# Transformer layer: rotary grouped-query attention plus top-two routed expert feed-forward

A Trainium2 kernel in raw Bass, and a series of changes to it. Each change is traced through the code, then its result is given.

The kernel normalises `x`, projects queries, keys, values and router logits, applies the rotary tables, routes each token to two experts, and then runs the expert slots and the attention groups. Five queues run side by side: sync and scalar start most DMAs, Pool fills constants, multiplies by the sine table and scatters and gathers rows, and the tensor, vector and scalar queues compute. Most working buffers come in pairs indexed by parity, and PSUM is divided into eight half-banks of 512 columns. Every order between queues is a hand-counted semaphore: a producer increments it on completion and a consumer waits for a count that is fixed or worked out from the loop indices. The opening score-maximum pass runs before the experts, and each later group's maxima are interleaved with the previous group's attention products.

## The inputs

The reference program's inputs, by name, type and shape:

~~~text
L0_attn_x: float32 [2, 1024, 256]
L0_attn_W_q: float32 [256, 256]
L0_attn_W_k: float32 [256, 64]
L0_attn_W_v: float32 [256, 64]
L0_attn_W_o: float32 [256, 256]
L0_ffn_Wr: float32 [256, 8]
L0_ffn_Wg: float32 [8, 256, 256]
L0_ffn_Wu: float32 [8, 256, 256]
L0_ffn_Wd: float32 [8, 256, 256]
~~~

## The kernel

This version passes the check below. Parts that the changes do not touch are left out, as marked.

~~~python
import math
from contextlib import ExitStack
import numpy as np
import concourse.bass as bass
from concourse import mybir
F32 = mybir.dt.float32
F32R = mybir.dt.float32r
I32 = mybir.dt.int32
U32 = mybir.dt.uint32
ALU = mybir.AluOpType
ACT = mybir.ActivationFunctionType
X_AXIS = mybir.AxisListType.X
P = 128
HD = 16
LN_EPS = 1e-5
CLAMP = 7.0
FAR = 3.0e38
def build(nc, x, w_q, w_k, w_v, w_o, w_r, w_g, w_u, w_d, cos_t, sin_t, out):
    B, S, D = x.shape
    C = D // P
    NH = w_q.shape[1] // HD
    KV = w_k.shape[1] // HD
    R = NH // KV
    E, _, F = w_g.shape
    NT = B * S // P
    ST_T = S // P
    G = B * KV
    HALF = S // 2
    KT = S // P
    QT = HALF // P
    TB = 4
    STACK = 4 * HD
    AUG = STACK + 2
    SLOTS = 2 * NT + E
    NA = R * QT * 2
# ... lines 36 to 39 left out
    q_hl = nc.dram_tensor("q_hl", [B, NH, 2 * HD, S], F32, kind="Internal").ap()
    k_st = nc.dram_tensor("k_st", [B, KV, STACK, S], F32, kind="Internal").ap()
    rows_in = nc.dram_tensor("rows_in", [SLOTS * P, D], F32, kind="Internal").ap()
    rows_out = nc.dram_tensor("rows_out", [SLOTS * P, D], F32, kind="Internal").ap()
    with ExitStack() as ctx:
        def sb(name, shape, dt=F32):
            return ctx.enter_context(nc.sbuf_tensor(name, shape, dt))
        def sem(name):
            return ctx.enter_context(nc.semaphore(name))
# ... lines 49 to 98 left out
        def in_spare(n, width):
            return spare[:, n * width:(n + 1) * width]
# ... lines 101 to 122 left out
        bank = [ctx.enter_context(nc.psum_tensor(f"bank{i}", [P, 1024], F32)) for i in range(4)]
        def half_bank(i):
            return bank[i // 2][:, 512 * (i % 2):512 * (i % 2) + 512]
# ... lines 126 to 160 left out
        rope_done = sem("rope_done")
        hi_ready = sem("hi_ready")
        lo_ready = sem("lo_ready")
        qk_stored = [sem(f"qk_stored{m}") for m in range(3)]
        route = sem("route")
        choices_ready = sem("choices_ready")
        counts_ready = sem("counts_ready")
        diff_ready = sem("diff_ready")
        gate_exp = sem("gate_exp")
        gates_ready = sem("gates_ready")
        places_ready = sem("places_ready")
        scattered = sem("scattered")
        rows_loaded = [sem(f"rows_loaded{i}") for i in range(2)]
        xt_ready = sem("xt_ready")
        rows_t_ready = sem("rows_t_ready")
        gu_ready = sem("gu_ready")
        silu_ready = sem("silu_ready")
        clip_done = sem("clip_done")
        act_ready = sem("act_ready")
        ht_ready = sem("ht_ready")
        act_t_ready = sem("act_t_ready")
        y_ready = sem("y_ready")
        y_copied = sem("y_copied")
        y_stored = [sem(f"y_stored{i}") for i in range(2)]
        qa_loaded = [sem(f"qa_loaded{h}") for h in range(2)]
        qb_loaded = [sem(f"qb_loaded{h}") for h in range(2)]
        ka_loaded = [sem(f"ka_loaded{p}") for p in range(2)]
        kb_loaded = [sem(f"kb_loaded{p}") for p in range(2)]
        v_staged = sem("v_staged")
        mx_scored = sem("mx_scored")
        mx_taken = sem("mx_taken")
        neg_mx_ready = sem("neg_mx_ready")
        mt_ready = sem("mt_ready")
        m_hi_ready = sem("m_hi_ready")
        m_ready = sem("m_ready")
        st_ready = sem("st_ready")
# ... lines 197 to 206 left out
        wo_ready = sem("wo_ready")
        fin_ready = sem("fin_ready")
        stored = [sem(f"stored{i}") for i in range(2)]
        block = ctx.enter_context(nc.Block())
        @block.sync
        def _(sp):
            def load_x(b, h):
                t0 = b * ST_T + h * TB
                sp.dma_start(xs[:, t0:t0 + TB, :], xt[:, t0:t0 + TB, :]).then_inc(x_loaded[h], 16)
# ... lines 216 to 239 left out
            def load_q(dst, done, g, h):
                b, kv = g // KV, g % KV
                src = q_hl[b].rearrange("(r k) d q -> k d r q", k=KV)[kv][:, :, h * HALF:(h + 1) * HALF]
                for j in range(2):
                    sp.dma_start(dst[h][2 * HD * j:2 * HD * (j + 1), :, :].bitcast(F32), src).then_inc(done[h], 16)
            def load_k(dst, done, g, p):
                sp.dma_start(dst[p][0:STACK, :].bitcast(F32), k_st[g // KV, g % KV]).then_inc(done[p], 16)
            def load_m(h):
                for row, part in ((STACK, m_hi), (STACK + 1, m_lo)):
                    sp.dma_start(qb[h][row:row + 1, :, :].rearrange("o r (t c) -> o (r t) c", c=P).bitcast(F32),
                                 part[h][:, :].bitcast(F32)).then_inc(qb_loaded[h], 16)
            for m in range(3):
                sp.wait_ge(qk_stored[m], (32, 32, 64)[m] * 2 * B)
            load_k(ka, ka_loaded, 0, 0)
            for h in range(2):
                load_q(qa, qa_loaded, 0, h)
            load_k(ka, ka_loaded, 1, 1)
            load_k(kb, kb_loaded, 0, 0)
            for h in range(2):
                load_q(qb, qb_loaded, 0, h)
                sp.wait_ge(mx_scored, NA * (h + 1))
                load_q(qa, qa_loaded, 1, h)
                sp.wait_ge(m_ready, h + 1)
                load_m(h)
            def load_rows(t, i):
                sp.dma_start(rows[i][:, :], rows_in[bass.ts(t, P), :]).then_inc(rows_loaded[i], 16)
            def store_rows(t, i):
                sp.wait_ge(y_copied, t + 1)
                sp.dma_start(rows_out[bass.ts(t, P), :], y_s[i][:, :]).then_inc(y_stored[i], 16)
            sp.wait_ge(scattered, 16 * 2 * NT)
            load_rows(0, 0)
            load_rows(1, 1)
            with sp.Fori(0, SLOTS // 2 - 1) as j:
                for i in range(2):
                    sp.wait_ge(xt_ready, 2 * j + i + 1)
                    load_rows(2 * j + i + 2, i)
                    store_rows(2 * j + i, i)
            for i in range(2):
                store_rows(SLOTS - 2 + i, i)
            def period(g, p, last):
                if not last:
                    sp.wait_ge(mx_scored, 2 * NA * (g + 1))
                    load_k(ka, ka_loaded, g + 2, p)
                sp.wait_ge(st_ready, 2 * KT * 2 * g + 1)
                load_k(kb, kb_loaded, g + 1, 1 - p)
                for h in range(2):
                    u = 2 * g + h
                    if not last:
                        sp.wait_ge(mx_scored, NA * (u + 3))
                        load_q(qa, qa_loaded, g + 2, h)
                    sp.wait_ge(st_ready, 2 * KT * (u + 1))
                    load_q(qb, qb_loaded, g + 1, h)
                    sp.wait_ge(m_ready, u + 3)
                    load_m(h)
            with sp.Fori(0, G // 2 - 1) as j:
                for p in range(2):
                    period(2 * j + p, p, False)
            period(G - 2, 0, True)
            def store(t, i):
                sp.wait_ge(fin_ready, t + 1)
                sp.dma_start(out_t[:, t, :], fin[i][:, :]).then_inc(stored[i], 16)
            with sp.Fori(0, NT // 2) as j:
                for i in range(2):
                    store(2 * j + i, i)
            for i in range(2):
                sp.wait_ge(stored[i], 16 * NT // 2)
        @block.gpsimd
        def _(pool):
            pool.memset(zeros[:, :], 0.0).then_inc(pool_made, 1)
            pool.memset(ident[:, :], 0.0).then_inc(pool_made, 1)
            pool.memset(earlier[:, :], 1.0).then_inc(pool_made, 1)
            pool.memset(ones[:, :], 1.0).then_inc(pool_made, 1)
            pool.memset(wo_s[:, :, :], 0.0).then_inc(pool_made, 1)
            pool.wait_ge(pool_made, 5)
            pool.affine_select(out=ident[:, :], in_=ident[:, :], compare_op=ALU.not_equal, fill=1.0,
                               base=0, pattern=[[-1, P]], channel_multiplier=1).then_inc(pool_made, 1)
            pool.affine_select(out=earlier[:, :], in_=earlier[:, :], compare_op=ALU.is_gt, fill=0.0,
                               base=0, pattern=[[1, P]], channel_multiplier=-1).then_inc(pool_made, 1)
            pool.memset(eps[:, :], LN_EPS).then_inc(pool_made, 1)
            pool.iota(expert_no[:, :, :], pattern=[[0, 2 * NT], [1, E]], base=0, channel_multiplier=0,
                      allow_small_or_imprecise_dtypes=True).then_inc(pool_made, 1)
            pool.iota(limit[:, :, :], pattern=[[0, E], [P, NT]], base=0, channel_multiplier=0,
                      allow_small_or_imprecise_dtypes=True).then_inc(pool_made, 1)
            pool.iota(slot_no[:, :, :], pattern=[[1, SLOTS], [0, E]], base=0, channel_multiplier=0,
                      allow_small_or_imprecise_dtypes=True).then_inc(pool_made, 1)
            for p in range(2):
                pool.memset(v_st[p][:, :, HD + 1:], 0.0).then_inc(pool_made, 1)
                pool.memset(v_st[p][:, :, HD:HD + 1], 1.0).then_inc(pool_made, 1)
            pool.wait_ge(pool_made, 15)
            for n, q in enumerate(qa + qb):
                pool.memset(q[STACK:P, :, :].bitcast(F32), 0.0).then_inc(stacks_padded, 1)
                pool.wait_ge(stacks_padded, n + 1)
            pool.sem_inc(o_t_free, 2)
            for b in range(B):
                for h in range(2):
                    k = 2 * b + h
                    for m in range(3):
                        rows_m = (P, P, KV * HD)[m]
                        pool.wait_ge(swapped, 3 * k + m + 1)
                        pool.tensor_tensor(rope_b[m][0:rows_m, :], rope_b[m][0:rows_m, :],
                                           sin_s[0:rows_m, h * HALF:(h + 1) * HALF], ALU.mult).then_inc(sin_done, 1)
            pool.wait_ge(places_ready, 1)
            pool.wait_ge(rows_zeroed, 16)
            for n in range(2 * NT):
                pool.indirect_dma_start(
                    out=rows_in[:, :], out_offset=bass.IndirectOffsetOnAxis(ap=place_i[:, n:n + 1], axis=0),
                    in_=xn[:, n % NT, :], in_offset=None).then_inc(scattered, 16)
            def stage_v(g, p):
                pool.tensor_copy(v_st[p][:, :, 0:HD],
                                 v_all[:, (g // KV) * ST_T:(g // KV + 1) * ST_T, (g % KV) * HD:(g % KV + 1) * HD]).then_inc(v_staged, 1)
# ... lines 350 to 353 left out
            for i in range(2):
                pool.wait_ge(y_stored[i], 16 * SLOTS // 2)
            def mix_tile(t):
                for k in range(2):
                    pool.indirect_dma_start(
                        out=y_got[k][:, :], out_offset=None, in_=rows_out[:, :],
                        in_offset=bass.IndirectOffsetOnAxis(ap=place_i[:, k * NT + t:k * NT + t + 1], axis=0)
                    ).then_inc(y_gathered, 16)
# ... lines 362 to 370 left out
            for g in range(G):
                for t in range(g * NT // G, (g + 1) * NT // G):
                    mix_tile(t)
                for h in range(2):
                    u = 2 * g + h
                    pool.wait_ge(attn_ready, u + 1)
                    q0 = (g // KV) * S + h * HALF
                    pool.tensor_copy(attn_t[:, g % KV, q0:q0 + HALF], o_t[h]).then_inc(o_t_free, 1)
                if g < G - 2:
                    pool.wait_ge(products_done, 2 * KT * (g + 1))
                    stage_v(g + 2, g % 2)
            pool.engine_nop().then_inc(mixed, 1) if False else None
        @block.scalar
        def _(act):
            for c in range(C):
                rows_c = slice(c * P, (c + 1) * P)
                act.dma_start(wqk[:, c, 0:NH * HD], w_q[rows_c, :]).then_inc(small_loaded, 16)
                act.dma_start(wqk[:, c, NH * HD:], w_k[rows_c, :]).then_inc(small_loaded, 16)
                act.dma_start(wvr[:, c, 0:KV * HD], w_v[rows_c, :]).then_inc(small_loaded, 16)
                act.dma_start(wvr[:, c, KV * HD:], w_r[rows_c, :]).then_inc(small_loaded, 16)
            act.dma_start(cos_s[:, :], cos_t).then_inc(small_loaded, 16)
            act.dma_start(sin_s[:, :], sin_t).then_inc(small_loaded, 16)
            act.wait_ge(pool_made, 8)
            for r in range(R):
                act.dma_start(wo_s[32 * r:32 * r + HD, :, :],
                              w_o.rearrange("(r k d) n -> r d k n", r=R, d=HD)[r]).then_inc(wo_loaded, 16)
            act.dma_start(rows_in.rearrange("(t p) d -> p t d", p=P),
                          zeros[:, :].unsqueeze(1).to_broadcast([P, SLOTS, D])).then_inc(rows_zeroed, 16)
            def copy_columns(k):
                for c in range(C):
                    act.wait_ge(tr_ready, C * k + c + 1)
                    if k >= 2:
                        act.wait_ge(pj_ready, 3 * (k - 1))
                    act.activation(xn_t[k % 2][:, c, :], tr_ps[c], ACT.Copy).then_inc(xn_t_ready, 1)
            for k in range(2 * B):
# ... lines 406 to 423 left out
            act.activation(gate_t[:, 1, :], gate_t[:, 0, :], ACT.Exp).then_inc(gate_exp, 1)
            def expert(t, i, first, last):
                if not first:
                    act.wait_ge(ht_ready, t)
                    act.activation(act_t[1 - i][:, :, :].rearrange("p c n -> p (c n)"), ht_ps[1 - i][:, 0:F],
                                   ACT.Copy).then_inc(act_t_ready, 1)
                if not last:
                    act.wait_ge(xt_ready, t + 2)
                    act.activation(rows_t[1 - i][:, :, :].rearrange("p c n -> p (c n)"), xt_ps[1 - i][:, 0:D],
                                   ACT.Copy).then_inc(rows_t_ready, 1)
                act.wait_ge(gu_ready, t + 1)
                act.activation(act_g[i][:, :], gu_ps[i][:, 0:F], ACT.Silu).then_inc(silu_ready, 1)
            act.wait_ge(xt_ready, 1)
            act.activation(rows_t[0][:, :, :].rearrange("p c n -> p (c n)"), xt_ps[0][:, 0:D],
                           ACT.Copy).then_inc(rows_t_ready, 1)
# ... lines 439 to 444 left out
            expert(SLOTS - 1, 1, False, True)
            act.wait_ge(ht_ready, SLOTS)
            act.activation(act_t[1][:, :, :].rearrange("p c n -> p (c n)"), ht_ps[1][:, 0:F],
                           ACT.Copy).then_inc(act_t_ready, 1)
            def exps(u, first=False):
                for kt in range(KT):
                    s = KT * u + kt
                    if not first or kt >= 2:
                        act.wait_ge(products_done, s - 1)
                    for j in range(2):
                        act.wait_ge(st_ready, 2 * s + j + 1)
                        act.activation(probs[kt % 2][:, 2 * j:2 * j + 2, :].rearrange("p r q -> p (r q)"),
                                       st_ps[j][:, :], ACT.Exp, scale=1.0 / math.sqrt(HD)).then_inc(exp_done, 1)
# ... lines 458 to 460 left out
            act.wait_ge(o_t_free, 2 * G + 2)
            def copy_attn(j, first=False):
                for i in range(2):
                    t = 2 * j + i
                    if not first:
                        act.wait_ge(wo_ready, t - 1)
                    act.activation(attn_c[i][:, :, :], attn_t[:, :, bass.ts(t, P)], ACT.Copy).then_inc(attn_copied, 1)
            copy_attn(0, True)
            with act.Fori(1, NT // 2) as j:
                copy_attn(j)
        @block.vector
        def _(dve):
            dve.sem_inc(o_free, 1)
            for p in range(2):
                nc.vector.memset(kb[p][STACK:P, :].bitcast(F32), 0.0).then_inc(vec_made, 1)
                nc.vector.memset(ka[p][STACK:P, :].bitcast(F32), 0.0).then_inc(vec_made, 1)
            dve.wait_ge(vec_made, 4)
            for p in range(2):
                nc.vector.memset(kb[p][STACK:AUG, :].bitcast(F32), 1.0).then_inc(vec_made, 1)
            for b in range(B):
                for h in range(2):
                    k = 2 * b + h
                    t0 = b * ST_T + h * TB
                    N_LN = 2
# ... lines 485 to 500 left out
            for b in range(B):
                for h in range(2):
# ... lines 503 to 505 left out
                    vr = vr_ps[:, 0:TB * (KV * HD + E)].rearrange("p (t n) -> p t n", t=TB)
                    nc.vector.tensor_copy(v_all[:, bass.ds(t0, TB), :], vr[:, :, 0:KV * HD]).then_inc(vr_taken, 1)
                    nc.vector.tensor_copy(logits[:, bass.ds(t0, TB), :], vr[:, :, KV * HD:]).then_inc(vr_taken, 1)
                    for m in range(3):
                        rows_m = (P, P, KV * HD)[m]
                        dve.wait_ge(pj_taken, 3 * k + m + 1)
                        dve.wait_ge(small_loaded, 16 * (4 * C + 2))
                        nc.vector.stream_shuffle(rope_b[m][0:rows_m, :], rope_a[m][0:rows_m, :],
                                                 [d ^ 1 for d in range(32)]).then_inc(swapped, 1)
                    for m in range(3):
                        rows_m = (P, P, KV * HD)[m]
                        dve.wait_ge(swapped, 3 * k + m + 1)
                        nc.vector.tensor_tensor(rope_a[m][0:rows_m, :], rope_a[m][0:rows_m, :],
                                                cos_s[0:rows_m, h * HALF:(h + 1) * HALF], ALU.mult).then_inc(cos_done, 1)
                    for m in range(3):
                        rows_m = (P, P, KV * HD)[m]
# ... lines 522 to 524 left out
                                                rope_b[m][0:rows_m, :], ALU.add).then_inc(rope_done, 1)
                    for m in range(3):
                        rows_m = (P, P, KV * HD)[m]
                        dve.wait_ge(hi_ready, 3 * k + m + 1)
                        dve.wait_ge(rope_done, 3 * k + m + 1)
                        nc.vector.tensor_tensor(rope_lo[m][0:rows_m, :], rope_a[m][0:rows_m, :],
                                                rope_hi[m][0:rows_m, :].bitcast(F32), ALU.subtract).then_inc(lo_ready, 1)
            n_route = [0]
            def link(ins):
                ins.then_inc(route, 1)
                n_route[0] += 1
                dve.wait_ge(route, n_route[0])
            dve.wait_ge(pool_made, 11)
            dve.wait_ge(vr_taken, 4 * B)
            numbers = expert_no[:, 0:NT, :]
            def pick(lg, k):
                link(nc.vector.tensor_reduce(top[:, k, :], lg[:, :, :], X_AXIS, ALU.max))
                link(nc.vector.tensor_tensor(cand[:, :, :], lg[:, :, :],
                                             top[:, k, :].unsqueeze(2).to_broadcast([P, NT, E]), ALU.is_ge))
                link(nc.vector.scalar_tensor_tensor(cand[:, :, :], cand[:, :, :], -float(E), numbers,
                                                    ALU.mult, ALU.add))
                link(nc.vector.tensor_reduce(choice[:, k, :], cand[:, :, :], X_AXIS, ALU.min))
                link(nc.vector.tensor_scalar(choice[:, k, :], choice[:, k, :], float(E), None, ALU.add))
                link(nc.vector.tensor_tensor(onehot[:, k, :, :], numbers,
                                             choice[:, k, :].unsqueeze(2).to_broadcast([P, NT, E]), ALU.is_equal))
# ... lines 550 to 596 left out
            def maxima(v, h, n0):
                for a in range(NA):
                    dve.wait_ge(mx_scored, n0 + a + 1)
                    nc.vector.reduce_max(mx[:, a // 2, a % 2:a % 2 + 1], mx_ps[a % 2], axis=X_AXIS).then_inc(mx_taken, 1)
                dve.wait_ge(mx_taken, n0 + NA)
                nc.vector.tensor_reduce(neg_mx[:, :], mx[:, :, :], X_AXIS, ALU.max, negate=True).then_inc(neg_mx_ready, 1)
            def split_maxima(v, h, loaded):
                dve.wait_ge(mt_ready, v + 1)
                if loaded is not None:
                    dve.wait_ge(qb_loaded[h], loaded)
                nc.vector.tensor_copy(m_hi[h][:, :], mt_ps[0:R * QT, 0:P]).then_inc(m_hi_ready, 1)
                dve.wait_ge(m_hi_ready, v + 1)
                nc.vector.tensor_tensor(m_lo[h][:, :], mt_ps[0:R * QT, 0:P], m_hi[h][:, :].bitcast(F32),
                                        ALU.subtract).then_inc(m_ready, 1)
# ... lines 611 to 613 left out
            def expert(t, i):
                dve.wait_ge(silu_ready, t + 1)
                nc.vector.tensor_scalar(act_g[i][:, :], act_g[i][:, :], CLAMP, -CLAMP, ALU.min, ALU.max).then_inc(clip_done, 1)
                dve.wait_ge(clip_done, t + 1)
                nc.vector.tensor_tensor(act_h[i][:, :], gu_ps[i][:, F:2 * F], act_g[i][:, :], ALU.mult).then_inc(act_ready, 1)
            def take_y(t, i, reused):
                dve.wait_ge(y_ready, t + 1)
                if reused is not None:
                    dve.wait_ge(y_stored[i], reused)
                nc.vector.tensor_copy(y_s[i][:, :], y_ps[i][:, 0:D]).then_inc(y_copied, 1)
            expert(0, 0)
            expert(1, 1)
# ... lines 626 to 636 left out
            def normalise(u, h):
# ... lines 638 to 644 left out
                nc.vector.tensor_tensor(n_b[:, :, :], o_b[:, :, :],
                                        rden[:, :].unsqueeze(2).to_broadcast([P, HALF // 32, 32]), ALU.mult).then_inc(norm, 1)
                dve.wait_ge(norm, 2 * u + 2)
                dve.wait_ge(o_t_free, u + 1)
                nc.vector.transpose(o_t[h], o_n[:, :]).then_inc(attn_ready, 1)
            with dve.Fori(0, G - 1) as g:
                for h in range(2):
                    u = 2 * g + h
                    maxima(u + 2, h, NA * (u + 2))
                    split_maxima(u + 2, h, 64 * (g + 1))
                    normalise(u, h)
            for h in range(2):
                normalise(2 * G - 2 + h, h)
            dve.wait_ge(mix, 4 * NT)
            def finish(j, first=False):
                for i in range(2):
                    t = 2 * j + i
                    dve.wait_ge(wo_ready, t + 1)
                    if not first:
                        dve.wait_ge(stored[i], 16 * j)
                    nc.vector.tensor_tensor(fin[i][:, :], wo_ps[i][:, 0:D], xs[:, t, :], ALU.add).then_inc(fin_ready, 1)
            finish(0, True)
            with dve.Fori(1, NT // 2) as j:
                finish(j)
        @block.tensor
        def _(pe):
            mm = nc.tensor.matmul
            pe.wait_ge(pool_made, 7)
            def columns(k):
                pe.wait_ge(xn_ready, k + 1)
                for c in range(C):
                    if k:
                        pe.wait_ge(xn_t_ready, C * (k - 1) + c + 1)
                    for j in range(TB):
                        last = nc.tensor.transpose(tr_ps[c][:, j * P:(j + 1) * P],
                                                   xn[:, k * TB + j, c * P:(c + 1) * P], ident[:, :])
                    last.then_inc(tr_ready, 1)
            NV = KV * HD + E
            columns(0)
            pe.wait_ge(small_loaded, 16 * (4 * C + 2))
            for k in range(2 * B):
                h = k % 2
                if k < 2 * B - 1:
                    columns(k + 1)
                pe.wait_ge(xn_t_ready, C * (k + 1))
                pe.wait_ge(vr_taken, 2 * k)
                for j in range(TB):
                    for c in range(C):
                        last = mm(vr_ps[:, j * NV:(j + 1) * NV], xn_t[h][:, c, j * P:(j + 1) * P], wvr[:, c, :],
                                  start=(c == 0), stop=(c == C - 1))
                last.then_inc(vr_ready, 1)
                for m in range(3):
                    rows_m = (P, P, KV * HD)[m]
                    pe.wait_ge(pj_taken, 3 * (k - 1) + m + 1 if k else 0)
                    for c in range(C):
                        last = mm(pj_ps[m][0:rows_m, :], wqk[:, c, m * P:m * P + rows_m], xn_t[h][:, c, :],
                                  start=(c == 0), stop=(c == C - 1))
                    last.then_inc(pj_ready, 1)
            pe.wait_ge(choices_ready, 1)
            hot = onehot[:, :, :, :].rearrange("p k t e -> p (k t e)")
            mm(rank_ps[:, 0:2 * NT * E], earlier[:, :], hot, start=True, stop=True)
            mm(total_ps[:, 0:2 * NT * E], ones[:, :], hot, start=True, stop=True).then_inc(counts_ready, 1)
            def turn_maxima(v):
                pe.wait_ge(neg_mx_ready, v + 1)
                nc.tensor.transpose(mt_ps[0:R * QT, 0:P], neg_mx[:, :], ident[:, :]).then_inc(mt_ready, 1)
            pe.wait_ge(vec_made, 6)
            pe.wait_ge(stacks_padded, 4)
            pe.wait_ge(ka_loaded[0], 16)
            for h in range(2):
                pe.wait_ge(qa_loaded[h], 32)
                for a in range(NA):
                    r, qt, kh = a // (2 * QT), a // 2 % QT, a % 2
                    if NA * h + a >= 2:
                        pe.wait_ge(mx_taken, NA * h + a - 1)
                    mm(mx_ps[a % 2], qa[h][:, r, qt * P:(qt + 1) * P], ka[0][:, kh * HALF:(kh + 1) * HALF],
                       start=True, stop=True).then_inc(mx_scored, 1)
                turn_maxima(h)
            def to_columns(t, i):
                for c in range(C):
                    last = nc.tensor.transpose(xt_ps[i][:, c * P:(c + 1) * P], rows[i][:, c * P:(c + 1) * P], ident[:, :])
                last.then_inc(xt_ready, 1)
            def gate_up(t, i):
                e = pe.value_load(slot_ei[0:1, bass.ds(t, 1)], min_val=0, max_val=E - 1)
                pe.wait_ge(rows_t_ready, t + 1)
                for c in range(C):
                    last = mm(gu_ps[i][:, :], rows_t[i][:, c, :], wgu[:, e, c, :], start=(c == 0), stop=(c == C - 1))
                last.then_inc(gu_ready, 1)
            def act_columns(t, i):
                pe.wait_ge(act_ready, t + 1)
                for c in range(C):
                    last = nc.tensor.transpose(ht_ps[i][:, c * P:(c + 1) * P], act_h[i][:, c * P:(c + 1) * P], ident[:, :])
                last.then_inc(ht_ready, 1)
            def down(t, i, reused):
                e = pe.value_load(slot_ei[0:1, bass.ds(t, 1)], min_val=0, max_val=E - 1)
                if reused:
                    pe.wait_ge(y_copied, t - 1)
                pe.wait_ge(act_t_ready, t + 1)
                for c in range(C):
                    last = mm(y_ps[i][:, 0:D], act_t[i][:, c, :], wdn[:, e, c, :], start=(c == 0), stop=(c == C - 1))
                last.then_inc(y_ready, 1)
            def expert(t, i, first, last, old=True):
                gate_up(t, i)
                if not first:
                    act_columns(t - 1, 1 - i)
                if not last:
                    pe.wait_ge(rows_loaded[1 - i], 16 * ((t + 1) // 2 + 1) if isinstance(t, int) else old)
                    to_columns(t + 1, 1 - i)
                if not first:
                    down(t - 1, 1 - i, not isinstance(t, int) or t >= 3)
            pe.wait_ge(places_ready, 1)
            pe.wait_ge(experts_loaded, 16 * 3 * C * E)
            pe.wait_ge(rows_loaded[0], 16)
            to_columns(0, 0)
            expert(0, 0, True, False)
# ... lines 759 to 764 left out
            expert(SLOTS - 2, 0, False, False)
            expert(SLOTS - 1, 1, False, True)
            act_columns(SLOTS - 1, 1)
            down(SLOTS - 1, 1, True)
            def score_max(h, p, a, n0):
                r, qt, kh = a // (2 * QT), a // 2 % QT, a % 2
                pe.wait_ge(mx_taken, n0 + a - 1)
                mm(mx_ps[a % 2], qa[h][:, r, qt * P:(qt + 1) * P], ka[p][:, kh * HALF:(kh + 1) * HALF],
                   start=True, stop=True).then_inc(mx_scored, 1)
            def scores(h, p, kt, s):
                for j in range(2):
                    if s is not None:
                        pe.wait_ge(exp_done, 2 * (s - 1) + j + 1)
                    for r in (2 * j, 2 * j + 1):
                        last = mm(st_ps[j][:, (r - 2 * j) * HALF:(r - 2 * j + 1) * HALF],
                                  kb[p][:, kt * P:(kt + 1) * P], qb[h][:, r, :], start=True, stop=True)
                    last.then_inc(st_ready, 1)
            def values(p, kt, s, u):
                pe.wait_ge(exp_done, 2 * (s + 1))
                if kt == 0:
                    pe.wait_ge(o_free, u + 1)
                for r in range(R):
                    last = mm(o_ps[32 * r:32 * (r + 1), :], v_st[p][:, kt, :], probs[kt % 2][:, r, :],
                              start=(kt == 0), stop=(kt == KT - 1))
                last.then_inc(products_done, 1)
            pe.wait_ge(y_copied, SLOTS)
            pe.wait_ge(kb_loaded[0], 16)
            pe.wait_ge(qb_loaded[0], 64)
            scores(0, 0, 0, None)
            def group(g, p, last):
                for h in range(2):
                    u = 2 * g + h
                    n0 = NA * (u + 2)
                    for kt in range(KT):
                        s = KT * u + kt
                        if kt < KT - 1:
                            scores(h, p, kt + 1, s + 1)
                        elif h == 0:
                            pe.wait_ge(qb_loaded[1], 64 * (g + 1))
                            scores(1, p, 0, s + 1)
                        elif not last:
                            pe.wait_ge(kb_loaded[1 - p], 16 * ((g - p) // 2 + p) + 16)
                            pe.wait_ge(qb_loaded[0], 64 * (g + 2))
                            scores(0, 1 - p, 0, s + 1)
                        if h == 0 and kt == 0:
                            pe.wait_ge(v_staged, g + 1)
                        values(p, kt, s, u)
                        if not last:
                            if kt == 0:
                                pe.wait_ge(qa_loaded[h], 32 * (g + 2))
                                if h == 0:
                                    pe.wait_ge(ka_loaded[1 - p], 16 * ((g - p) // 2 + p) + 16)
                            for a in range(NA // KT * kt, NA // KT * (kt + 1)):
                                score_max(h, 1 - p, a, n0)
                    if not last:
                        turn_maxima(u + 2)
            with pe.Fori(0, G // 2 - 1) as j:
                for p in range(2):
                    group(2 * j + p, p, False)
            group(G - 2, 0, False)
            group(G - 1, 1, True)
            pe.wait_ge(wo_loaded, 16 * R)
            def project(j, first=False):
                for i in range(2):
                    t = 2 * j + i
                    pe.wait_ge(attn_copied, t + 1)
                    if not first:
                        pe.wait_ge(fin_ready, t - 1)
                    for kv in range(KV):
                        last = mm(wo_ps[i][:, 0:D], attn_c[i][:, kv, :], wo_s[:, kv, :], start=(kv == 0), stop=(kv == KV - 1))
                    last.then_inc(wo_ready, 1)
            project(0, True)
            with pe.Fori(1, NT // 2) as j:
                project(j)
def rope_tables(seq):
    half = HD // 2
    freqs = (np.float32(1.0) / np.power(np.float32(10000.0), np.arange(half, dtype=np.float32) / np.float32(half))).astype(np.float32)
    angles = np.arange(seq, dtype=np.float32)[:, None] * freqs[None, :]
    dims = np.arange(P) % HD
    sign = np.where(dims % 2 == 0, -1.0, 1.0).astype(np.float32)
    cos_t = np.cos(angles)[:, dims // 2].T
    sin_t = np.sin(angles)[:, dims // 2].T * sign[:, None]
    return np.ascontiguousarray(cos_t, np.float32), np.ascontiguousarray(sin_t, np.float32)
NAMES = ["L0_attn_x", "L0_attn_W_q", "L0_attn_W_k", "L0_attn_W_v", "L0_attn_W_o",
         "L0_ffn_Wr", "L0_ffn_Wg", "L0_ffn_Wu", "L0_ffn_Wd"]
def kernel(**inputs):
    import concourse.bacc as bacc
    from concourse.bass_utils import run_bass_kernel_spmd
    nc = bacc.Bacc("TRN2", target_bir_lowering=False, num_devices=1)
    arrays = {f"in_{n}": np.ascontiguousarray(inputs[n]) for n in NAMES}
    seq = arrays["in_L0_attn_x"].shape[1]
    arrays["rope_cos"], arrays["rope_sin"] = rope_tables(seq)
    args = [nc.dram_tensor(n, a.shape, F32, kind="ExternalInput").ap() for n, a in arrays.items()]
    out = nc.dram_tensor("out", arrays["in_L0_attn_x"].shape, F32, kind="ExternalOutput").ap()
    build(nc, *args, out)
    r = run_bass_kernel_spmd(nc, [arrays], core_ids=[0])
    return r.results[0]["out"]
~~~

## The check

Each version is built for the chip and then run in the instruction-level simulator with its race detector on. The run must end, and the outputs must be finite and agree with the reference within bounds. A version can fail by a data race (a PSUM bank conflict among them), a semaphore race, a deadlock, NaN or inf, wrong values, a read of memory that it has not written, or a refusal by the build. The simulator fills memory that was never written with NaN and refuses most reads of bytes that still belong to an earlier tile.

## Change 1, to the kernel above

~~~diff
--- before.py
+++ after.py
@@ -788,6 +788,17 @@
                               start=(kt == 0), stop=(kt == KT - 1))
                 last.then_inc(products_done, 1)
             pe.wait_ge(y_copied, SLOTS)
+            pe.wait_ge(ka_loaded[0], 16)
+            for h in range(2):
+                pe.wait_ge(qa_loaded[h], 32)
+                for a in range(NA):
+                    r, qt, kh = a // (2 * QT), a // 2 % QT, a % 2
+                    if NA * h + a >= 2:
+                        pe.wait_ge(mx_taken, NA * h + a - 1)
+                    mm(mx_ps[a % 2], qa[h][:, r, qt * P:(qt + 1) * P], ka[0][:, kh * HALF:(kh + 1) * HALF],
+                       start=True, stop=True).then_inc(mx_scored, 1)
+                turn_maxima(h)
+            pe.wait_ge(vec_made, 2)
             pe.wait_ge(kb_loaded[0], 16)
             pe.wait_ge(qb_loaded[0], 64)
             scores(0, 0, 0, None)
@@ -824,18 +835,14 @@
             group(G - 2, 0, False)
             group(G - 1, 1, True)
             pe.wait_ge(wo_loaded, 16 * R)
-            def project(j, first=False):
+            with pe.Fori(0, NT // 2) as j:
                 for i in range(2):
                     t = 2 * j + i
                     pe.wait_ge(attn_copied, t + 1)
-                    if not first:
-                        pe.wait_ge(fin_ready, t - 1)
+                    pe.wait_ge(fin_ready, 2 * j)
                     for kv in range(KV):
                         last = mm(wo_ps[i][:, 0:D], attn_c[i][:, kv, :], wo_s[:, kv, :], start=(kv == 0), stop=(kv == KV - 1))
                     last.then_inc(wo_ready, 1)
-            project(0, True)
-            with pe.Fori(1, NT // 2) as j:
-                project(j)
 def rope_tables(seq):
     half = HD // 2
     freqs = (np.float32(1.0) / np.power(np.float32(10000.0), np.arange(half, dtype=np.float32) / np.float32(half))).astype(np.float32)
~~~

The change repeats the opening score-maximum pass on the tensor queue after the expert work, adds a `vec_made` wait, and folds `project` into one loop waiting for `fin_ready` at `2 * j`. Two things are to be checked: whether `mx_scored` and `mt_ready` increments still match the steps their waiters count, and whether the repeated reads of `qa` are ordered against `load_q(qa, qa_loaded, 1, h)`.

`scores` covers four values of r and a half spans four tiles, so NA is 4 * 4 * 2 = 32. The opening pass posts `mx_scored` 1 to 64, and its last wait for `mx_taken` is at 62. The repeated pass posts 65 to 128 but asks again for 1 to 62, already seen. The vector loop's `maxima(u + 2, h, NA * (u + 2))` at u = 0 opens on 65, the repeated a = 0, and reads `mx_ps[0]`. The repeated a = 2 and later even steps write `mx_ps[0]` again without awaiting that read. `mt_ready` also runs two ahead. A tensor write and a vector read share one PSUM bank unordered.

`load_q(qa, qa_loaded, 1, h)` precedes `load_rows(0, 0)` on the sync queue, and the tensor queue has waited for `rows_loaded[0]`. The Trainium skill's page "DMA: Bandwidth & Descriptors" makes that increment land after the engines' earlier writes. The repeated reads of `qa` are therefore ordered, but they meet group 1's queries against `ka[0]`, which the sync queue's first `period` may refill for group 2 meanwhile, as its wait for `mx_scored` at 64 is already met. That second fault needs a DMA to be started, while the vector read at 65 needs only the first repeated matmul, so the bank conflict is likely met first.

Verdict: it fails with a data race.

Result: the version failed with a data race.

~~~text
PsumBankConflict: PSUM bank conflict (core 0): DVE READ(bank2) and the earlier PE WRITE(bank2) both use PSUM bank 4, partitions 0-31, and nothing orders them: the earlier instruction is PE instruction #495 and engine DVE is only synchronized with PE instructions through #477. Two engines may not access one 2048-byte PSUM bank within the same 32-partition quadrant at the same time, reads included and whether or not their bytes overlap (here partitions 0-127 on PE and 0-127 on DVE): the bank is one single-ported RAM per partition and the hardware does not arbitrate. On trn2 the NEFF runs to completion and NRT reports TRAINIUM_NC_ERROR_TYPE_PSUM_COLLISION (NRT_EXEC_COMPLETED_WITH_ERR, code 1004), a colliding read can return corrupted data and a colliding Activation or DVE write is mostly dropped; measured for every pairing of a PE write, an Activation read or write and a DVE read or write in one block, clean across quadrants and across banks. Order the two with a semaphore wait, or put them on different banks. (neuron-cc's scheduler fences such pairs, in a pass concourse does not run; Tile serializes the accesses to each PSUM bank.)
[cut]
~~~

## Change 2, to the kernel above

~~~diff
--- before.py
+++ after.py
@@ -681,7 +681,6 @@
                     last.then_inc(tr_ready, 1)
             NV = KV * HD + E
             columns(0)
-            pe.wait_ge(small_loaded, 16 * (4 * C + 2))
             for k in range(2 * B):
                 h = k % 2
                 if k < 2 * B - 1:
~~~

The change removes the tensor queue's wait on `small_loaded` between `columns(0)` and the projection loop. Two things are to be checked: whether the first matmuls into `vr_ps` and `pj_ps` read `wvr` and `wqk` only after their DMAs have landed, and whether the remaining wait on `xn_t_ready` carries the completion of those DMAs to the tensor queue.

The scalar queue starts 4 * C + 2 DMAs that each add 16 to `small_loaded`, among them both column ranges of `wvr[:, c, :]` and of `wqk[:, c, :]`. At k = 0 the tensor queue issues `columns(1)`, waits for `xn_t_ready` at C and `vr_taken` at 0, and its first matmul into `vr_ps` reads `wvr[:, 0, :]`. The vector queue's `dve.wait_ge(small_loaded, 16 * (4 * C + 2))` stands behind its own copies out of `vr_ps`, so it lies downstream of that matmul and cannot guard it.

`xn_t_ready` is posted by `copy_columns`, an activation that reads `tr_ps[c]` after a wait on `tr_ready`. The weight DMAs were started earlier on that scalar queue, but the Trainium skill's page "DMA: Bandwidth & Descriptors" accepts only the full completion semaphore as proof that data has landed. The activation's increment shows that the copy finished and that the DMAs were issued.

The tensor queue thus reads `wvr` having observed nothing of `small_loaded`. `wqk` has the same gap, met second because the `pj_ps` matmuls come later.

Verdict: it fails with a data race.

Result: the version failed with a data race.

~~~text
RaceCondition: Single-core race (core 0)
READ(wvr) without proper synchronization with prior op WRITE(wvr) that updates small_loaded to 48, but this READ only waited on small_loaded >= 0. The prior op is SDMA packets on HWDGE queue of Activation (qActDynamicHW) engines 0,1,2,3,4,5,6,7,8,9,10,11,12,13,14,15 (#2 on engine 0).
Prior Instruction I-891 : ACT DMACopy out=[dt.float32@wvr_set:[[144, 128], [1, 64]]] in=[dt.float32@in_L0_attn_W_v_set:[[64, 128], [1, 64]]] queue=qActDynamicHW mode=Copy oob_is_err=True cce_op=AluOpType.bypass single_packet=False ant_dge_precooked=True  update:S[small_loaded]+=16
[cut]
~~~

## Change 3, to the kernel above

~~~diff
--- before.py
+++ after.py
@@ -534,7 +534,6 @@
                 ins.then_inc(route, 1)
                 n_route[0] += 1
                 dve.wait_ge(route, n_route[0])
-            dve.wait_ge(pool_made, 11)
             dve.wait_ge(vr_taken, 4 * B)
             numbers = expert_no[:, 0:NT, :]
             def pick(lg, k):
~~~

The change removes the vector queue's wait for `pool_made` to reach 11 before the routing steps. Two things are to be checked: whether the remaining waits order the vector queue's reads of `expert_no`, `limit` and `slot_no` after Pool's iotas, and whether `pool.wait_ge(pool_made, 15)` precedes Pool work, such as that signalled by `sin_done`, whose completion the vector queue awaits before routing.

Pool posts `pool_made` 1 to 5 for memsets, 6 and 7 for `affine_select`, 8 for `eps`, and 9, 10 and 11 for the iotas of `expert_no`, `limit` and `slot_no`. `pick` reads `numbers = expert_no[:, 0:NT, :]` on the vector queue. The wait left just above it, `dve.wait_ge(vr_taken, 4 * B)`, counts that queue's own copies. The tensor queue's wait for 7 and the scalar queue's for 8 both stop short of 9. The order has to come through Pool.

Four memsets of `v_st` post 12 to 15, so `pool.wait_ge(pool_made, 15)` needs every one of the fifteen, all three iotas included. It stands ahead of the rope loop, so each multiply of `rope_b[m]` that posts `sin_done` is issued with the iotas complete. The vector queue's sum, which posts `rope_done`, reads `rope_b` and so awaits `sin_done`, and `dve.wait_ge(rope_done, 3 * k + m + 1)` follows for all 6 * B pairs of k and m.

Routing comes after those loops on the same queue. The chain iota, 15, `sin_done`, `rope_done`, `pick` covers all three tables.

Verdict: it passes the check.

Result: the version passed the check.
